# A change to a kernel

A Trainium2 kernel in raw Bass. Each change is traced through the code before it is run; then its result is given, and at the end why.

## The kernel

This version passes the check below. Parts that the changes do not touch are left out, as marked.

~~~python
from contextlib import ExitStack
import concourse.bass as bass
from concourse import mybir
F32 = mybir.dt.float32
F32R = mybir.dt.float32r
BF16 = mybir.dt.bfloat16
F16 = mybir.dt.float16
F8 = mybir.dt.float8e4
ALU = mybir.AluOpType
ACT = mybir.ActivationFunctionType
AX = mybir.AxisListType
P = 128
# ... lines 13 to 19 left out
        self.n, self.at, self.g, self.buf, self.live = n, at, g, n % 2, True
NO_PIECE = Piece(-1, 0, 0)
NO_PIECE.live = False
def pieces_of(sizes):
    return [Piece(n, sum(sizes[:n]), g) for n, g in enumerate(sizes)]
def wait(eng, sem, count):
    if count <= 0:
        return
    eng.wait_ge(sem, count)
def is_piece(k, n):
    return k.live and k.n == n
# ... lines 31 to 33 left out
def xattn_ffn_kernel(nc, x, ctx_in, W_diff, b_diff, ln_g, ln_b, W1, b1, W2, b2, Wf, bf, out):
    B, S, D = x.shape
    HID = W1.shape[0]
    HB = HID // P
    assert D == P and 2 * S == P
    T = B * S // P
    G = 4
    C = G * D
    NC = T // G
    chunks = pieces_of([G] * NC)
    pairs = pieces_of([G] * (NC - 1) + [2] * 2)
    pieces = pieces_of([G] * (NC - 1) + [2] * 2)
    NA, NP = len(pairs), len(pieces)
    EPW = 256
    x_d = x.rearrange("b s d -> (b s) d").rearrange("(t p) d -> p t d", p=P)
# ... lines 49 to 55 stand in the diff
        def sb(name, shape, dt=F32):
            return ctx.enter_context(nc.sbuf_tensor(name, shape, dt))
        def sem(name):
            return ctx.enter_context(nc.semaphore(name))
        bank = [ctx.enter_context(nc.psum_tensor(f"bank{i}", [P, 512], F32)) for i in range(8)]
        X = sb("X", [P, T * D])
        TQK = sb("TQK", [P, 2 * T * D])
        TQ = TQK[:, 0:T * D]
        TK = TQK[:, T * D:2 * T * D]
        F = sb("F", [P, T * D])
        PV = sb("PV", [P, T * (D + 1)])
        SUM = sb("SUM", [P, 2 * T])
        SUMQ, SUMK = SUM[:, 0:T], SUM[:, T:2 * T]
        NORM = sb("NORM", [P, 2 * T])
        RNORM = sb("RNORM", [P, 2 * T])
        GAINQ = sb("GAINQ", [P, T])
        GAINK = sb("GAINK", [P, T])
        HALFK = sb("HALFK", [P, T])
        SHIFT = sb("SHIFT", [P, T])
        NRATIO = sb("NRATIO", [P, T])
        LRATIO = sb("LRATIO", [P, T])
        VARF = NRATIO
# ... lines 78 to 85 left out
        b1c = sb("b1c", [P, HB])
        b1_raw = sb("b1_raw", [P, HB])
        W2T = sb("W2T", [P, HB * D])
# ... lines 89 to 92 left out
        bd_r, b2_r, g_r, b_r, bf_r = (rows[:, i * D:(i + 1) * D] for i in range(5))
# ... lines 94 to 98 left out
        b_col = sb("b_col", [P, 1])
        LN_c = sb("LN_c", [P, 4 * C])
        ctx_c = LN_c[:, 0:2 * C]
        q_c = sb("q_c", [P, 2 * C])
        vT_c = sb("vT_c", [P, 2 * C])
        diff_c, dT_c = q_c, vT_c
        lT_c = sb("lT_c", [P, 2 * C])
        E_c = sb("E_c", [P, 2 * C])
        hTh = sb("hTh", [P, 2 * C], F32R)
        hTl = sb("hTl", [P, 2 * C], F32R)
        xstat = sb("xstat", [P, 2 * G * 6])
        xmv = sb("xmv", [P, 2 * G * 2])
        xgap = sb("xgap", [P, 2 * G])
        xvar = sb("xvar", [P, 2 * G])
        xrstd = sb("xrstd", [P, 2 * G])
        nrden = sb("nrden", [P, 2 * G])
        sso = sb("sso", [P, 2 * G])
        ovar = sb("ovar", [P, 2 * G])
        orstd = sb("orstd", [P, 2 * G])
        hid_c = TQ[:, 0:2 * HB * C]
        h_c = (E_c[:, C:2 * C], q_c[:, C:2 * C])
        xq_c = ctx_c[:, 0:C // 2].bitcast(F8)
# ... lines 121 to 127 stand in the diff
        wq = [SUM[:, :], NORM[:, :], RNORM[:, :]]
        centre = E_c[:, D:2 * D]
        sel_raw = E_c[:, 2 * D:3 * D]
        VT_B, P_B = (bank[0], bank[7]), (bank[1], bank[2], bank[6])
        D_B, L_B, S_B, EP_B = bank[2], bank[3], (bank[4], bank[7]), (bank[5], bank[6], bank[1])
        M1_B, M2_B, HT_B, XQ_B, FF_B = (bank[2], bank[3], bank[7]), (bank[4], bank[1]), bank[0], bank[5], bank[6]
        def last_of(at):
            return [k for k in (at(5), at(4)) if k.live and (k.n >= XQ_HERE) == (k is at(4))]
        def chunk(t, k):
            return t[:, k.at * D:(k.at + k.g) * D]
# ... lines 138 to 144 stand in the diff
            return min(n, NC - 1)
        def tile(t, k, i):
            return t[:, k.buf * C + i * D:k.buf * C + (i + 1) * D]
        def hid(k, j):
            return hid_c[:, (k.buf * HB + j) * C:(k.buf * HB + j) * C + k.g * D]
        def m1_bank(k, j):
            return M1_B[(HB * k.n + j) % 3][:, 0:k.g * D]
        def ep_bank(k, i):
            return EP_B[(k.at + i) // 2 % 3]
        def tanh_both(k):
            return TQK[:, :].rearrange("p (s c) -> p s c", s=2)[:, :, k.at * D:(k.at + k.g) * D]
        def ln_both(k):
            return LN_c[:, :].rearrange("p (b s c) -> p b s c", b=2, s=2)[:, k.buf, :, 0:k.g * D]
        def ln_tile(side, k, i):
            at = (2 * k.buf + side) * C + i * D
            return LN_c[:, at:at + D]
        def tiles(ap):
            return ap.rearrange("p (t d) -> p t d", d=D)
        def of_tiles(t, k):
            return t[:, k.at:k.at + k.g]
        def per_tile(t, k, i):
            return t[:, k.at + i:k.at + i + 1]
        def all_tile(t, k, i, width=D):
            return t[:, (k.at + i) * width:(k.at + i + 1) * width]
        def over_tiles(row, g=G):
            return row.unsqueeze(1).broadcast_to([P, g, D])
# ... lines 171 to 175 left out
        wd_in, bd_in, rows_in, w_in, wf_in, consts = (
            sem("wd_in"), sem("bd_in"), sem("rows_in"), sem("w_in"), sem("wf_in"), sem("consts"))
        row_step, bd_ready, b1_ready = sem("row_step"), sem("bd_ready"), sem("b1_ready")
        br_in, sel_step, sel_ready, hl_step, bd_hl_ready = (
            sem("br_in"), sem("sel_step"), sem("sel_ready"), sem("hl_step"), sem("bd_hl_ready"))
        rows_ready, wd_ps, wd_sb, w_ps, w_sb = (
            sem("rows_ready"), sem("wd_ps"), sem("wd_sb"), sem("w_ps"), sem("w_sb"))
        b1_ps, w_done, wf_step, wf_q, wf_ps, wf_sb = (
            sem("b1_ps"), sem("w_done"), sem("wf_step"), sem("wf_q"), sem("wf_ps"), sem("wf_sb"),
            )
        bf_done = sem("bf_done")
        b2_added = [sem(f"b2_added{i}") for i in range(3)]
        bf_added = [sem(f"bf_added{i}") for i in range(3)]
        x_in = [sem(f"x_in{i}") for i in range(2)]
        ctx_sem = [sem(f"ctx_in{i}") for i in range(2)]
        x_bn, x_halves, x_terms = sem("x_bn"), sem("x_halves"), sem("x_terms")
        x_var, x_rstd, xb_ready = sem("x_var"), sem("x_rstd"), sem("xb_ready")
# ... lines 193 to 199 stand in the diff
        dT_ps, dT_sb, lT_ps, lT_sb = sem("dT_ps"), sem("dT_sb"), sem("lT_ps"), sem("lT_sb")
        s_ps, e_ready, ep_ps, rden, f_half = sem("s_ps"), sem("e_ready"), sem("ep_ps"), sem("rden"), sem("f_half")
        fvar_ready, feps_ready = sem("fvar_ready"), sem("feps_ready")
        h_ready, hT_ps, hi_ready, lo_ready = sem("h_ready"), sem("hT_ps"), sem("hi_ready"), sem("lo_ready")
        m1_ps, gelu_ready, m2_ps, o_ready = sem("m1_ps"), sem("gelu_ready"), sem("m2_ps"), sem("o_ready")
        fln_ready, frstd, ovar_ready, oeps_ready, orstd_ready = (
            sem("fln_ready"), sem("frstd"), sem("ovar_ready"), sem("oeps_ready"), sem("orstd_ready"))
        xn_ready, x1_ready, x1_bn, x1_halves, x1_terms, x1_var, x1_rstd = (
            sem("xn_ready"), sem("x1_ready"), sem("x1_bn"), sem("x1_halves"), sem("x1_terms"), sem("x1_var"),
            sem("x1_rstd"))
        xq_ready, xqT_ps, xqT_sb, ff_ps, r16_ready, y_ready = (
            sem("xq_ready"), sem("xqT_ps"), sem("xqT_sb"), sem("ff_ps"), sem("r16_ready"), sem("y_ready"))
        xq16_ready, xqT_in = sem("xq16_ready"), [sem(f"xqT_in{i}") for i in range(2)]
        stored, w1u_sb, wt_sb = sem("stored"), sem("w1u_sb"), sem("wt_sb")
        CONSTS = 8
        W_AT = 6
        block = ctx.enter_context(nc.Block())
        @block.sync
        def _(sp):
            def load(k):
                wait(sp, tanh_k, k.n - 1)
                wait(sp, vT_ps, k.n - 1)
                sp.dma_start(tiles(buf(ctx_c, k)), ctx_d[:, k.at:k.at + k.g]).then_inc(ctx_sem[k.buf], 16)
                wait(sp, x_var, k.n - 1)
                sp.dma_start(tiles(chunk(X, k)), x_d[:, k.at:k.at + k.g]).then_inc(x_in[k.buf], 16)
            for k in chunks[0:5]:
# ... lines 226 to 228 left out
            load(chunks[5])
            sp.dma_start(W2_raw, W2).then_inc(w_in, 16)
            load(chunks[6])
            sp.dma_start(g_col[:, :], ln_g.unsqueeze(1), allow_slow_non_contiguous=True).then_inc(w_in, 16)
            sp.dma_start(b_col[:, :], ln_b.unsqueeze(1), allow_slow_non_contiguous=True).then_inc(w_in, 16)
            sp.dma_start(b1_raw[:, :], b1.rearrange("(j p) -> p j", p=P),
                         allow_slow_non_contiguous=True).then_inc(w_in, 16)
            for k in chunks[7:]:
                load(k)
            for row, vec in ((b2_r, b2), (g_r, ln_g), (bf_r, bf)):
                sp.dma_start(row, vec.unsqueeze(0).broadcast_to([P, D])).then_inc(rows_in, 16)
            sp.wait_ge(bd_hl_ready, 1)
            sp.dma_start(Wf_raw, Wf).then_inc(wf_in, 16)
            def phase3(at):
                for k in last_of(at):
                    sp.wait_ge(y_ready, k.n + 1)
                    sp.dma_start(out_d[:, k.at:k.at + k.g], tiles(chunk(F, k))).then_inc(stored, 16)
                k = at(3)
                if k.live and k.n < XQ_HERE:
                    sp.wait_ge(xq16_ready, k.n + 1)
                    wait(sp, ff_ps, k.n - 1)
                    sp.dma_start_transpose(tiles(buf(xqT_c, k)), buf(xq16_c, k)).then_inc(xqT_in[k.buf], 16)
            run_steps(pieces, 4, phase3)
            sp.wait_ge(stored, 16 * NP)
        @block.gpsimd
        def _(pool):
            pool.memset(ident[:, :], 0.0).then_inc(consts, 1)
            pool.wait_ge(consts, 1)
            pool.affine_select(out=ident[:, :], in_=ident[:, :], compare_op=ALU.not_equal, fill=1.0,
                               base=0, pattern=[[-1, P]], channel_multiplier=1).then_inc(consts, 1)
            pool.memset(pow_c[:, :], -0.5).then_inc(consts, 1)
            pool.wait_ge(consts, 3)
            pool.tensor_scalar(centre, ident[:, :], -1.0 / D, None, ALU.add).then_inc(consts, 1)
            pool.memset(eps_c[:, :], LN_EPS).then_inc(consts, 1)
# ... lines 263 to 268 stand in the diff
                    pool.wait_ge(x_var, k.n + 1)
# ... lines 270 to 311 stand in the diff
                pool.dma_start(tiles(chunk(F, k)), over_tiles(b2_r, k.g), accum_op=ALU.add).then_inc(b2_added[k.n % 3], 16)
            pool.wait_ge(rows_ready, 1)
            add_b2(pieces[0])
            n = [0]
            def link(ins):
                n[0] += 1
                ins.then_inc(wf_step, 1)
                pool.wait_ge(wf_step, n[0])
            pool.wait_ge(wf_in, 16)
            link(pool.tensor_scalar(wq[0], Wf_raw, E4M3FN_MAX, -E4M3FN_MAX, ALU.min, ALU.max))
            link(pool.tensor_scalar(wq[1], wq[0], E4M3_SAFE, -E4M3_SAFE, ALU.min, ALU.max))
            link(pool.tensor_copy(Wf8[:, :], wq[1], saturate=False))
            link(pool.tensor_copy(wq[1], Wf8[:, :]))
            link(pool.tensor_scalar(wq[2], wq[0], 0.5, None, ALU.mult))
            link(pool.tensor_copy(Wf8[:, :], wq[2], saturate=False))
            link(pool.tensor_copy(wq[2], Wf8[:, :]))
            link(pool.tensor_scalar(wq[2], wq[2], 2.0, None, ALU.mult))
            link(pool.tensor_tensor(wq[0], wq[0], wq[0], ALU.mult))
            link(pool.tensor_scalar(wq[0], wq[0], E4M3_SAFE * E4M3_SAFE, None, ALU.is_gt))
            link(pool.tensor_tensor(wq[2], wq[2], wq[1], ALU.subtract))
            link(pool.tensor_tensor(wq[2], wq[2], wq[0], ALU.mult))
            pool.tensor_tensor(wq[1], wq[1], wq[2], ALU.add).then_inc(wf_q, 1)
            def out_power(k):
                pool.wait_ge(ovar_ready, k.n + 1)
                wait(pool, xn_ready, k.n - 1)
                pool.tensor_tensor(buf(ovar, k, G), buf(sso, k, G), eps_c[:, 0:k.g], ALU.add).then_inc(oeps_ready, 1)
# ... lines 338 to 340 left out
            def x1_power(x1):
                pool.wait_ge(x1_var, x1.n + 1)
                wait(pool, xq_ready, x1.n - 1)
                pool.tensor_tensor(buf(xrstd, x1, G), buf(xvar, x1, G), pow_c[:, 0:x1.g],
                                   ALU.pow).then_inc(x1_rstd, 1)
            def add_bf(x1):
                pool.wait_ge(xq_ready, x1.n + 1)
                if x1.n < BF_HERE:
                    pool.dma_start(tiles(chunk(F, x1)), over_tiles(bf_r, x1.g),
                                   accum_op=ALU.add).then_inc(bf_added[x1.n % 3], 16)
                else:
                    pool.tensor_tensor(tiles(chunk(F, x1)), tiles(chunk(F, x1)), over_tiles(bf_r, x1.g),
                                       ALU.add).then_inc(bf_done, 1)
            def norm_power(v):
                pool.wait_ge(fvar_ready, v.n + 1)
                two = slice(pieces[v.n // 2 * 2].at, v.at + v.g)
                cols = two.stop - two.start
                pool.tensor_tensor(VARF[:, two], VARF[:, two], eps_c[:, 0:cols], ALU.add).then_inc(feps_ready, 1)
                pool.wait_ge(feps_ready, v.n // 2)
                pool.tensor_tensor(RSTDF[:, two], VARF[:, two], pow_c[:, 0:cols], ALU.pow).then_inc(frstd, 1)
# ... lines 361 to 383 left out
        def _(act):
            act.dma_start(Wd_raw, W_diff).then_inc(wd_in, 16)
            act.dma_start(bd_r, b_diff.unsqueeze(0).broadcast_to([P, D])).then_inc(bd_in, 16)
            act.dma_start(b_r, ln_b.unsqueeze(0).broadcast_to([P, D])).then_inc(br_in, 16)
            act.wait_ge(wd_ps, 1)
            act.activation(WdT[:, :], bank[6][:, 0:D], ACT.Copy).then_inc(wd_sb, 1)
            def phase1(at):
                k = at(0)
                if k.live:
                    act.wait_ge(ctx_sem[k.buf], 16 * (k.n // 2 + 1))
                    for i in range(k.g):
                        last = act.activation(all_tile(TK, k, i), tile(ctx_c, k, i), ACT.Tanh,
                                              accum_out=per_tile(SUMK, k, i))
                    last.then_inc(tanh_k, 1)
                    act.wait_ge(vT_ps, k.n + 1)
                    wait(act, P_ps, k.n - 1)
                    act.activation(buf(vT_c, k), VT_B[k.buf][:, 0:k.g * D], ACT.Copy).then_inc(vT_sb, 1)
                k = at(1)
                if k.live:
                    act.wait_ge(P_ps, k.n + 1)
                    if is_piece(k, 0):
                        act.wait_ge(consts, CONSTS)
                    act.activation(pv_chunk(k), tiles(P_B[k.n % 3][:, 0:k.g * D]), ACT.Copy).then_inc(P_sb, 1)
                k = at(2)
                if k.live:
                    act.wait_ge(q_ready, k.n + 1)
                    for i in range(k.g):
                        last = act.activation(all_tile(TQ, k, i), all_tile(F, k, i), ACT.Tanh,
                                              accum_out=per_tile(SUMQ, k, i))
                    last.then_inc(tanh_q, 1)
                if is_piece(k, W_AT + 2):
                    act.wait_ge(w1u_sb, 1)
                    act.wait_ge(w_in, 16 * 5)
                    act.activation(W1h[:, :], W1u, ACT.Identity, scale=g_col[:, 0:1]).then_inc(w_sb, 1)
            run_steps(chunks, 2, phase1)
            act.preload_act_table_set("natural_log_exp_and_others")
            def upper_half(h):
                act.wait_ge(hT_ps, h.n + 1)
                wait(act, m1_ps, HB * (h.n - 1))
                act.activation(buf(hTh, h), HT_B[:, 0:h.g * D], ACT.Copy).then_inc(hi_ready, 1)
            def gelu(m, j):
                act.wait_ge(m1_ps, HB * m.n + (j + 1))
                if j == 0:
                    wait(act, m2_ps, m.n - 1)
                act.activation(hid(m, j), m1_bank(m, j), ACT.Gelu, bias=b1c[:, j:j + 1]).then_inc(gelu_ready, 1)
            def squares(k):
                act.wait_ge(f_half, (k.at + k.g) // 2)
                for i in range(k.g):
                    last = act.activation(all_tile(TK, k, i), all_tile(F, k, i), ACT.Square,
                                          scale=float(D) ** -0.5, accum_out=per_tile(VARF, k, i))
# ... lines 434 to 441 stand in the diff
                last.then_inc(kpart_act, 1)
            def phase2(at):
                k = at(0)
                if k.live:
                    wait(act, lr_ready, k.n - 1)
                    wait(act, lr_pool, wholes(k.n - 1))
# ... lines 448 to 456 stand in the diff
                    wait(act, ep_ps, k.n - 1)
                    act.activation(buf(E_c, k, G * S), S_B[k.buf][:, 0:k.g * S], ACT.Exp,
# ... lines 459 to 464 stand in the diff
                    upper_half(pieces[1])
                    gelu(pieces[0], 2)
                    squares(pieces[3])
                    gelu(pieces[0], 3)
                k = at(1)
                if k.live:
                    wait(act, s_ps, k.n - 1)
                    act.wait_ge(dT_ps, k.n + 1)
                    act.activation(buf(dT_c, k), D_B[:, 0:k.g * D], ACT.Copy).then_inc(dT_sb, 1)
                    act.wait_ge(lT_ps, k.n + 1)
                    act.activation(buf(lT_c, k), L_B[:, 0:k.g * D], ACT.Copy).then_inc(lT_sb, 1)
                k = at(-1)
                if k.live:
                    kparts(k)
                k = at(0)
                if k.n >= NA - 2 and k.live:
                    first = pieces[k.n - (NA - 2)]
                    squares(first)
                    act.wait_ge(fvar_ready, first.n + 1)
                    act.activation(of_tiles(VARF, first), of_tiles(VARF, first), ACT.Ln,
                                   bias=eps_c[:, 0:1]).then_inc(fln_ready, 1)
                    act.wait_ge(fln_ready, first.n + 1)
                    act.activation(of_tiles(RSTDF, first), of_tiles(VARF, first), ACT.Exp,
                                   scale=-0.5).then_inc(frstd, 1)
# ... lines 489 to 498 stand in the diff
                wait(act, y_ready, q.n - 1)
                act.activation(buf(r16_c, q), FF_B[:, 0:q.g * D], ACT.Copy).then_inc(r16_ready, 1)
            def out_squares(o):
                act.wait_ge(o_ready, o.n + 1)
                wait(act, oeps_ready, o.n - 1)
                for i in range(o.g):
                    last = act.activation(all_tile(TK, o, i), all_tile(F, o, i), ACT.Square,
                                          scale=float(D) ** -0.5,
                                          accum_out=sso[:, o.buf * G + i:o.buf * G + i + 1])
                last.then_inc(ovar_ready, 1)
            def phase3(at):
                h, m, o, c = at(0), at(1), at(2), at(3)
# ... lines 511 to 513 left out
                if is_piece(m, 1):
# ... lines 515 to 537 left out
            for q in pieces[XQ_HERE:]:
                act.wait_ge(xqT_ps, q.n - XQ_HERE + 1)
                wait(act, ff_ps, q.n - 1)
# ... lines 541 to 543 left out
        def _(dve):
            def centre_row(row, steps_before):
                n = steps_before
                dve.tensor_reduce(row_mean[:, :], row, AX.X, ALU.add).then_inc(row_step, 1)
                dve.wait_ge(row_step, n + 1)
                dve.tensor_scalar(row_mean[:, :], row_mean[:, :], 1.0 / D, None, ALU.mult).then_inc(row_step, 1)
                dve.wait_ge(row_step, n + 2)
                return dve.tensor_scalar(row, row, row_mean[:, :], None, ALU.subtract)
# ... lines 552 to 564 left out
            centre_row(bd_r, 0).then_inc(bd_ready, 1)
            dve.wait_ge(bd_ready, 1)
            split_row(bd_r, bd_hl[:, :], 0).then_inc(bd_hl_ready, 1)
            def stats_terms(k, taken, halves):
                st = xstat[:, k.buf * G * 6:(k.buf * G + k.g) * 6].rearrange("p (t s) -> p t s", s=6)
                mv = xmv[:, k.buf * G * 2:(k.buf * G + k.g) * 2].rearrange("p (t s) -> p t s", s=2)
                gap = buf(xgap, k, G)
                dve.wait_ge(taken, k.n + 1)
                dve.tensor_tensor(mv, st[:, :, 1:3], st[:, :, 4:6], ALU.add)
                dve.tensor_tensor(gap, st[:, :, 1], st[:, :, 4], ALU.subtract).then_inc(halves, 1)
            def stats_halves(k, halves, terms):
                mv = xmv[:, k.buf * G * 2:(k.buf * G + k.g) * 2].rearrange("p (t s) -> p t s", s=2)
                gap = buf(xgap, k, G)
                dve.wait_ge(halves, k.n + 1)
                dve.scalar_tensor_tensor(out=gap, in0=gap, scalar=0.25, in1=gap, op0=ALU.mult, op1=ALU.mult)
                dve.tensor_scalar(mv[:, :, 1], mv[:, :, 1], 1.0 / D, LN_EPS, ALU.mult, ALU.add)
                dve.tensor_scalar(mv[:, :, 0], mv[:, :, 0], 0.5, None, ALU.mult).then_inc(terms, 1)
            def stats_var(k, terms, done):
# ... lines 583 to 598 stand in the diff
                dve.tensor_tensor(NRATIO[:, cols], norm[:, 1], rnorm[:, 0], ALU.mult)
# ... lines 600 to 606 stand in the diff
                    dve.wait_ge(x_in[s.buf], 16 * (s.n // 2 + 1))
                    for i in range(s.g):
                        last = dve.bn_stats(xstat[:, (s.buf * G + i) * 6:(s.buf * G + i + 1) * 6], all_tile(X, s, i))
                    last.then_inc(x_bn, 1)
                if r.live:
                    dve.wait_ge(tanh_q, r.n + 1)
                    dve.wait_ge(pb_ps, r.n + 1)
                    dve.tensor_tensor(chunk(F, r), P_B[r.n % 3][:, 0:r.g * D], chunk(F, r), ALU.add).then_inc(pq_ready, 1)
                if is_piece(r, W_AT):
                    dve.wait_ge(w_ps, 1)
# ... lines 617 to 632 stand in the diff
                        m = (q.buf * G + i) * 2
# ... lines 634 to 645 stand in the diff
                                  ALU.mult).then_inc(h_ready, 1)
            def lower_half(h):
                dve.wait_ge(hi_ready, h.n + 1)
                dve.tensor_tensor(buf(hTl, h), HT_B[:, 0:h.g * D], buf(hTh, h).bitcast(F32),
                                  ALU.subtract).then_inc(lo_ready, 1)
# ... lines 651 to 658 stand in the diff
                                                        in1=tile(diff_c, k, i), op0=ALU.mult, op1=ALU.add)
                    last.then_inc(diff_ready, 1)
# ... lines 661 to 671 stand in the diff
                k = at(2)
                if is_piece(k, NA - 2):
                    lower_half(pieces[0])
                if k.live:
                    dve.wait_ge(ep_ps, k.n + 1)
                    for i in range(0, k.g, 2):
                        o = k.buf * G + i
                        last = dve.reciprocal(nrden[:, o:o + 2],
                                              ep_bank(k, i)[:, :].rearrange("p (t w) -> p t w", w=EPW)[:, :, D])
                    last.then_inc(rden, 1)
                    dve.wait_ge(rden, k.n + 1)
                    for i in range(k.g):
                        ep = ep_bank(k, i)[:, (i % 2) * EPW:(i % 2) * EPW + D]
                        last = dve.scalar_tensor_tensor(out=all_tile(F, k, i), in0=ep,
                                                        scalar=nrden[:, k.buf * G + i:k.buf * G + i + 1],
                                                        in1=all_tile(F, k, i), op0=ALU.mult, op1=ALU.add)
                        if i % 2 == 1:
                            last.then_inc(f_half, 1)
                if is_piece(k, NA - 2):
                    dve.wait_ge(frstd, 2)
                    dve.wait_ge(dT_ps, NA - 1)
# ... lines 693 to 700 stand in the diff
                dve.wait_ge(m2_ps, o.n + 1)
                dve.wait_ge(b2_added[o.n % 3], 16 * (o.n // 3 + 1))
                dve.tensor_tensor(chunk(F, o), M2_B[o.buf][:, 0:o.g * D], chunk(F, o), ALU.add).then_inc(o_ready, 1)
            def residual(x1):
                dve.wait_ge(orstd_ready, x1.n + 1)
                for i in range(x1.g):
                    last = dve.scalar_tensor_tensor(out=all_tile(F, x1, i), in0=all_tile(F, x1, i),
                                                    scalar=orstd[:, x1.buf * G + i:x1.buf * G + i + 1],
                                                    in1=g_r, op0=ALU.mult, op1=ALU.mult)
                last.then_inc(xn_ready, 1)
                dve.wait_ge(xn_ready, x1.n + 1)
                dve.tensor_tensor(chunk(F, x1), chunk(X, x1), chunk(F, x1), ALU.add).then_inc(x1_ready, 1)
            def x1_moments(x1):
                dve.wait_ge(x1_ready, x1.n + 1)
                for i in range(x1.g):
                    at_i = x1.buf * G + i
                    last = dve.bn_stats(xstat[:, at_i * 6:at_i * 6 + 6], all_tile(F, x1, i))
                last.then_inc(x1_bn, 1)
            def quantise(q):
                wait(dve, xq16_ready, min(q.n - 1, XQ_HERE))
                wait(dve, xqT_ps, q.n - 1 - XQ_HERE)
                dve.wait_ge(x1_rstd, q.n + 1)
                for i in range(q.g):
                    m = (q.buf * G + i) * 2
                    last = dve.tensor_scalar(tile(xq_c, q, i), all_tile(F, q, i), xmv[:, m:m + 1],
                                             xrstd[:, q.buf * G + i:q.buf * G + i + 1],
                                             ALU.subtract, ALU.mult, saturate=False)
                last.then_inc(xq_ready, 1)
            def result(y):
# ... lines 730 to 734 left out
                dve.tensor_tensor(chunk(F, y), buf(r16_c, y), chunk(F, y), ALU.add).then_inc(y_ready, 1)
            def x1_stats(x1):
                x1_moments(x1)
                wait(dve, x1_rstd, x1.n - 1)
# ... lines 739 to 759 left out
            dve.wait_ge(xb_ready, NC)
# ... lines 761 to 774 left out
        def _(pe):
            pe.wait_ge(consts, CONSTS)
            pe.wait_ge(wd_in, 16)
            pe.matmul(bank[6][:, 0:D], Wd_raw, centre, start=True, stop=True).then_inc(wd_ps, 1)
            def phase1(at):
                k = at(0)
                if k.live:
                    pe.wait_ge(ctx_sem[k.buf], 16 * (k.n // 2 + 1))
                    wait(pe, vT_sb, k.n - 1)
# ... lines 784 to 787 left out
                if k.live:
                    if is_piece(k, 0):
                        pe.wait_ge(wd_sb, 1)
                    pe.wait_ge(vT_sb, k.n + 1)
                    wait(pe, pq_ready, k.n - 2)
# ... lines 793 to 796 left out
                k = at(2)
                if k.live:
                    if is_piece(k, 0):
                        pe.wait_ge(bd_hl_ready, 1)
                        pe.wait_ge(sel_ready, 1)
                    pe.wait_ge(P_sb, k.n + 1)
                    pe.matmul(P_B[k.n % 3][:, 0:k.g * D], sel[:, :], over_tiles(bd_hl[:, :], k.g), start=False, stop=True,
                              skip_group_check=True).then_inc(pb_ps, 1)
                if is_piece(k, W_AT):
                    pe.wait_ge(w_in, 16 * 5)
                    for j in range(HB):
                        pe.transpose(bank[3][:, j * D:(j + 1) * D], W1_raw[:, j * D:(j + 1) * D], ident[:, :])
                        last = pe.matmul(bank[4][:, j * D:(j + 1) * D], W2_raw[:, j * D:(j + 1) * D], centre,
                                         start=True, stop=True)
                    last.then_inc(w_ps, 1)
            run_steps(chunks, 2, phase1)
            pe.wait_ge(wt_sb, 1)
            for j in range(HB):
                last = pe.matmul(bank[5][:, j:j + 1], W1u[:, j * D:(j + 1) * D], b_col[:, :], start=True, stop=True)
            last.then_inc(b1_ps, 1)
            def turn_h(h):
                pe.wait_ge(h_ready, h.n + 1)
                wait(pe, lo_ready, h.n)
                wait(pe, hi_ready, h.n)
                for i in range(h.g):
                    last = pe.transpose(HT_B[:, i * D:(i + 1) * D], h_c[h.buf][:, i * D:(i + 1) * D], ident[:, :])
                last.then_inc(hT_ps, 1)
            def mlp1(m, j):
                if j == 0:
                    pe.wait_ge(hi_ready, m.n + 1)
                    pe.wait_ge(lo_ready, m.n + 1)
                wait(pe, gelu_ready, HB * m.n + (j - 2))
                ps = m1_bank(m, j)
                w_hi, w_lo = W1h[:, j * P:(j + 1) * P], W1l[:, j * P:(j + 1) * P]
                pe.matmul(ps, w_hi, buf(hTh, m), start=True, stop=False)
                pe.matmul(ps, w_hi, buf(hTl, m), start=False, stop=False)
                pe.matmul(ps, w_lo, buf(hTh, m), start=False, stop=True).then_inc(m1_ps, 1)
            def mlp2(m, j):
                if j == 0:
                    wait(pe, o_ready, m.n - 1)
                pe.wait_ge(gelu_ready, HB * m.n + (j + 1))
                for i in range(m.g):
                    last = pe.matmul(M2_B[m.buf][:, i * D:(i + 1) * D], hid(m, j)[:, i * D:(i + 1) * D],
                                     W2T[:, j * D:(j + 1) * D], start=(j == 0 and i == 0), stop=(j == HB - 1),
                                     skip_group_check=True)
                if j == HB - 1:
                    last.then_inc(m2_ps, 1)
            def phase2(at):
# ... lines 845 to 850 stand in the diff
                        o = (i % 2) * EPW
                        if i % 2 == 0:
                            wait(pe, f_half, (k.at + i) // 2 - 2)
                        for b in range(2):
                            rows_b = slice(b * S, (b + 1) * S)
                            last = pe.matmul(ep_bank(k, i)[rows_b, o:o + D + 1],
                                             buf(E_c, k, G * S)[rows_b, i * S:(i + 1) * S],
                                             all_tile(PV, k, i, D + 1)[rows_b, :], start=True, stop=True)
                    last.then_inc(ep_ps, 1)
                if is_piece(k, NA - 1):
                    mlp1(pieces[0], 2)
                    turn_h(pieces[1])
                k = at(1)
                if k.live:
                    pe.wait_ge(dT_sb, k.n + 1)
                    pe.wait_ge(lT_sb, k.n + 1)
                    wait(pe, e_ready, k.n - 1)
                    for i in range(k.g):
                        for b in range(2):
                            rows_b = slice(b * S, (b + 1) * S)
# ... lines 871 to 873 left out
                if is_piece(k, NA - 1):
                    mlp1(pieces[0], 0)
                    mlp1(pieces[0], 1)
                k = at(0)
                if k.live:
                    pe.wait_ge(diff_ready, k.n + 1)
                    pe.wait_ge(diff_pool, wholes(k.n + 1))
                    wait(pe, dT_sb, k.n)
                    for i in range(k.g):
                        last = pe.transpose(D_B[:, i * D:(i + 1) * D], tile(diff_c, k, i), ident[:, :])
                    last.then_inc(dT_ps, 1)
                    pe.wait_ge(lr_ready, k.n + 1)
                    pe.wait_ge(lr_pool, wholes(k.n + 1))
                    wait(pe, lT_sb, k.n)
# ... lines 888 to 894 stand in the diff
                h, m, q = at(0), at(1), at(4)
                if m.live and m.n > 0:
                    mlp1(m, 0)
                    mlp1(m, 1)
                if h.live and h.n > 1:
                    turn_h(h)
                if is_piece(m, 1):
                    pe.wait_ge(f_half, T // 2)
                    pe.wait_ge(wf_q, 1)
                    pe.transpose(XQ_B[:, 0:D], wq[1], ident[:, :]).then_inc(wf_ps, 1)
                if is_piece(q, 0):
                    pe.wait_ge(wf_sb, 1)
                if q.live and q.n >= XQ_HERE:
                    pe.wait_ge(xq_ready, q.n + 1)
                    wait(pe, xqT_sb, q.n - XQ_HERE)
# ... lines 910 to 925 left out
                if q.live:
                    wait(pe, r16_ready, q.n)
# ... lines 928 to 950 left out
~~~

## The check

Each version is built for the chip and then run in the instruction-level simulator with its race detector on. The run must end, and the outputs must be finite and agree with the reference within bounds. A version can fail by a data race, a semaphore race, a deadlock, NaN or inf, wrong values, a read of memory that it has not written, or a refusal by the build. The simulator fills memory that was never written with NaN and refuses most reads of bytes that still belong to an earlier tile.

## Change 1, to the kernel above

~~~diff
--- before.py
+++ after.py
@@ -49,7 +49,8 @@
     ctx_d = ctx_in.rearrange("b s d -> (b s) d").rearrange("(t p) d -> p t d", p=P)
     out_d = out.rearrange("b s d -> (b s) d").rearrange("(t p) d -> p t d", p=P)
     EARLY = 2
-    NORMS = NC - 2
+    NORM_CUTS = (0, 4, 8, 12, NC)
+    LRATIOS = NORM_CUTS[-2]
     BF_HERE = NP - 3
     XQ_HERE = NP - 3
     with ExitStack() as ctx:
@@ -121,7 +122,7 @@
         xqT_c = ctx_c[:, C:2 * C].bitcast(BF16)
         xq16_c = LN_c[:, 3 * C:4 * C].bitcast(BF16)
         r16_c = LN_c[:, 2 * C:3 * C].bitcast(F16)
-        qpart_c = RNORM[:, :]
+        qpart_c = E_c[:, C:C + D]
         Wd_raw = E_c[:, 0:D]
         W1_raw, W1u = LN_c[:, 2 * C:2 * C + HB * D], LN_c[:, 3 * C:3 * C + HID]
         W2_raw = lT_c[:, 0:HID]
@@ -138,7 +139,10 @@
         def buf(t, k, width=C):
             return t[:, k.buf * width:k.buf * width + k.g * width // G]
         def by_act(k):
-            return k.g // 2
+            return k.g // 2 if k.n > 0 else 0
+        def wait_norms(eng, k):
+            if k.live and k.n in NORM_CUTS:
+                eng.wait_ge(norms, NORM_CUTS.index(k.n) + 1)
         def by_dve(k):
             return 3 if k.g == G else k.g
         def wholes(n):
@@ -193,7 +197,8 @@
         q_ready, pb_ps, pq_ready = sem("q_ready"), sem("pb_ps"), sem("pq_ready")
         tanh_k, tanh_q = sem("tanh_k"), sem("tanh_q")
         vT_ps, vT_sb, P_ps, P_sb = sem("vT_ps"), sem("vT_sb"), sem("P_ps"), sem("P_sb")
-        norm_step, halfk_ready, norms, lratio = sem("norm_step"), sem("halfk_ready"), sem("norms"), sem("lratio")
+        norm_sum, norm_inv, halfk_ready, norms, lratio = (
+            sem("norm_sum"), sem("norm_inv"), sem("halfk_ready"), sem("norms"), sem("lratio"))
         kpart, kpart_act, ln_ready, diff_ready, lr_ready = (
             sem("kpart"), sem("kpart_act"), sem("ln_ready"), sem("diff_ready"), sem("lr_ready"))
         qpart, diff_pool, lnq_pool, lr_pool = sem("qpart"), sem("diff_pool"), sem("lnq_pool"), sem("lr_pool")
@@ -263,6 +268,10 @@
             pool.tensor_copy(ident8[:, :], ident[:, :], saturate=False).then_inc(consts, 1)
             pool.memset(half_c[:, :], TANH_SHIFT).then_inc(consts, 1)
             pool.memset(PV[:, :].rearrange("p (t w) -> p t w", w=D + 1)[:, :, D:D + 1], -1.0).then_inc(consts, 1)
+            def add_to_x(k):
+                pool.wait_ge(q_ready, k.n + 1)
+                pool.tensor_tensor(tiles(chunk(X, k)), tiles(chunk(X, k)), over_tiles(b_r, k.g),
+                                   ALU.add).then_inc(xb_ready, 1)
             def phase1(at):
                 k = at(0)
                 if k.live:
@@ -270,42 +279,46 @@
                     wait(pool, q_ready, k.n - 1)
                     pool.tensor_tensor(buf(xrstd, k, G), buf(xvar, k, G), pow_c[:, 0:k.g], ALU.pow).then_inc(x_rstd, 1)
                 k = at(1)
-                if k.live:
-                    pool.wait_ge(q_ready, k.n + 1)
+                if k.live and k.n < NC - 1:
                     if is_piece(k, 0):
                         pool.wait_ge(br_in, 16)
-                    pool.tensor_tensor(tiles(chunk(X, k)), tiles(chunk(X, k)), over_tiles(b_r, k.g),
-                                       ALU.add).then_inc(xb_ready, 1)
+                    add_to_x(k)
             run_steps(chunks, 1, phase1)
+            def kparts(k):
+                wait(pool, dT_ps, k.n - 1)
+                wait_norms(pool, k)
+                for i in range(by_act(k), k.g):
+                    last = pool.tensor_scalar(tile(diff_c, k, i), all_tile(TK, k, i), per_tile(GAINK, k, i),
+                                              per_tile(SHIFT, k, i), ALU.mult, ALU.add)
+                last.then_inc(kpart, 1)
             def phase2(at):
                 k = at(0)
                 if k.live:
-                    wait(pool, dT_ps, k.n - 1)
-                    if is_piece(k, NORMS):
-                        pool.wait_ge(norms, 2)
-                    for i in range(by_act(k), k.g):
-                        last = pool.tensor_scalar(tile(diff_c, k, i), all_tile(TK, k, i), per_tile(GAINK, k, i),
-                                                  per_tile(SHIFT, k, i), ALU.mult, ALU.add)
-                    last.then_inc(kpart, 1)
+                    if k.n > 1:
+                        kparts(k)
                     if k.g == G:
                         i = G - 1
                         pool.wait_ge(kpart, k.n + 1)
-                        if is_piece(k, 0):
-                            pool.wait_ge(norms, 2)
                         pool.tensor_scalar(qpart_c, all_tile(TQ, k, i), per_tile(GAINQ, k, i), None,
                                            ALU.mult).then_inc(qpart, 1)
                         pool.wait_ge(qpart, k.n + 1)
                         pool.tensor_tensor(tile(diff_c, k, i), qpart_c, tile(diff_c, k, i),
                                            ALU.add).then_inc(diff_pool, 1)
+                        if is_piece(k, 0):
+                            kparts(pairs[1])
                         pool.wait_ge(ln_ready, k.n + 1)
                         if is_piece(k, 0):
                             pool.wait_ge(lratio, 1)
+                        if is_piece(k, LRATIOS):
+                            pool.wait_ge(lratio, 2)
                         pool.tensor_scalar(ln_tile(0, k, i), ln_tile(0, k, i), per_tile(LRATIO, k, i), None,
                                            ALU.add).then_inc(lnq_pool, 1)
                         pool.wait_ge(lnq_pool, k.n + 1)
                         pool.tensor_tensor(ln_tile(1, k, i), ln_tile(0, k, i), ln_tile(1, k, i),
                                            ALU.subtract).then_inc(lr_pool, 1)
-            pool.wait_ge(norms, 1)
+                if is_piece(k, NA - 2):
+                    add_to_x(chunks[NC - 1])
+            kparts(pairs[0])
             run_steps(pairs, 0, phase2)
             def add_b2(k):
                 pool.wait_ge(h_ready, k.n + 1)
@@ -434,8 +447,7 @@
                 last.then_inc(fvar_ready, 1)
             def kparts(k):
                 wait(act, dT_ps, k.n - 1)
-                if is_piece(k, NORMS):
-                    act.wait_ge(norms, 2)
+                wait_norms(act, k)
                 for i in range(by_act(k)):
                     last = act.activation(tile(diff_c, k, i), all_tile(TK, k, i), ACT.Identity,
                                           bias=per_tile(SHIFT, k, i), scale=per_tile(GAINK, k, i))
@@ -448,9 +460,9 @@
                     wait(act, lT_ps, k.n - 1)
                     act.activation(ln_both(k), tanh_both(k), ACT.Ln, bias=half_c[:, 0:1],
                                    scale=TANH_GAIN).then_inc(ln_ready, 1)
-                if is_piece(k, 0):
-                    act.wait_ge(norms, 2)
-                    act.activation(LRATIO[:, :], NRATIO[:, :], ACT.Ln).then_inc(lratio, 1)
+                if is_piece(k, LRATIOS - 2):
+                    act.wait_ge(norms, len(NORM_CUTS) - 1)
+                    act.activation(LRATIO[:, LRATIOS * G:], NRATIO[:, LRATIOS * G:], ACT.Ln).then_inc(lratio, 1)
                 k = at(2)
                 if k.live:
                     act.wait_ge(s_ps, k.n + 1)
@@ -459,6 +471,7 @@
                                    scale=-float(D) ** -0.5).then_inc(e_ready, 1)
                 if is_piece(k, NA - 1):
                     act.preload_act_table_set("gelu_and_others")
+                    act.wait_ge(b1_ready, 1)
                     gelu(pieces[0], 0)
                     gelu(pieces[0], 1)
                     squares(pieces[2])
@@ -489,10 +502,9 @@
                 if is_piece(at(2), NA - 2):
                     upper_half(pieces[0])
             act.wait_ge(w_done, 1)
-            act.wait_ge(b1_ready, 1)
             act.wait_ge(sel_ready, 1)
-            act.wait_ge(norms, 1)
-            kparts(pairs[0])
+            act.wait_ge(norms, len(NORM_CUTS) - 2)
+            act.activation(LRATIO[:, 0:LRATIOS * G], NRATIO[:, 0:LRATIOS * G], ACT.Ln).then_inc(lratio, 1)
             run_steps(pairs, 2, phase2)
             def rounded(q):
                 act.wait_ge(ff_ps, q.n + 1)
@@ -583,16 +595,22 @@
                 mv = xmv[:, k.buf * G * 2:(k.buf * G + k.g) * 2].rearrange("p (t s) -> p t s", s=2)
                 dve.wait_ge(terms, k.n + 1)
                 dve.tensor_tensor(buf(xvar, k, G), buf(xgap, k, G), mv[:, :, 1], ALU.add).then_inc(done, 1)
-            def take_norms(first, end, part):
-                cols, n = slice(first * G, end * G), 2 * part
-                sums, norm, rnorm = (t[:, :].rearrange("p (s t) -> p s t", s=2)[:, :, cols] for t in (SUM, NORM, RNORM))
-                dve.wait_ge(tanh_k, end)
-                dve.wait_ge(tanh_q, end)
+            def of_norms(part):
+                cols = slice(NORM_CUTS[part] * G, NORM_CUTS[part + 1] * G)
+                return cols, [t[:, :].rearrange("p (s t) -> p s t", s=2)[:, :, cols] for t in (SUM, NORM, RNORM)]
+            def norm_sums(part):
+                cols, (sums, norm, rnorm) = of_norms(part)
+                dve.wait_ge(tanh_k, NORM_CUTS[part + 1])
+                dve.wait_ge(tanh_q, NORM_CUTS[part + 1])
                 dve.tensor_scalar(norm, sums, TANH_GAIN, TANH_SHIFT * D + PROB_EPS,
-                                  ALU.mult, ALU.add).then_inc(norm_step, 1)
-                dve.wait_ge(norm_step, n + 1)
-                dve.reciprocal(rnorm, norm).then_inc(norm_step, 1)
-                dve.wait_ge(norm_step, n + 2)
+                                  ALU.mult, ALU.add).then_inc(norm_sum, 1)
+            def norm_inverses(part):
+                cols, (sums, norm, rnorm) = of_norms(part)
+                dve.wait_ge(norm_sum, part + 1)
+                dve.reciprocal(rnorm, norm).then_inc(norm_inv, 1)
+            def norm_gains(part):
+                cols, (sums, norm, rnorm) = of_norms(part)
+                dve.wait_ge(norm_inv, part + 1)
                 dve.tensor_scalar(HALFK[:, cols], rnorm[:, 1], TANH_SHIFT, None, ALU.mult).then_inc(halfk_ready, 1)
                 dve.tensor_scalar(GAINK[:, cols], rnorm[:, 1], -TANH_GAIN, None, ALU.mult)
                 dve.tensor_scalar(GAINQ[:, cols], rnorm[:, 0], TANH_GAIN, None, ALU.mult)
@@ -600,7 +618,8 @@
                 dve.wait_ge(halfk_ready, part + 1)
                 dve.scalar_tensor_tensor(out=SHIFT[:, cols], in0=rnorm[:, 0], scalar=TANH_SHIFT, in1=HALFK[:, cols],
                                          op0=ALU.mult, op1=ALU.subtract).then_inc(norms, 1)
-                dve.wait_ge(norms, part + 1)
+            def norm_part(r):
+                return NORM_CUTS.index(r.n) - 1 if r.live and r.n in NORM_CUTS[1:] else None
             def phase1(at):
                 s, q, r = at(0), at(1), at(3)
                 if s.live:
@@ -617,16 +636,21 @@
                     dve.tensor_copy(W1u, bank[3][:, :]).then_inc(w1u_sb, 1)
                 if is_piece(r, W_AT + 1):
                     dve.tensor_copy(W2T[:, :], bank[4][:, :]).then_inc(wt_sb, 1)
-                if is_piece(q, NC - 1):
+                if is_piece(r, W_AT + 4):
                     dve.wait_ge(w_sb, 1)
                     dve.scalar_tensor_tensor(out=W1l[:, :], in0=bank[3][:, :], scalar=g_col[:, 0:1],
                                              in1=W1h[:, :].bitcast(F32), op0=ALU.mult,
                                              op1=ALU.subtract).then_inc(w_done, 1)
+                part = norm_part(r)
+                if part is not None:
+                    norm_sums(part)
                 if s.live:
                     wait(dve, q_ready, s.n - 1)
                     stats_terms(s, x_bn, x_halves)
                     stats_halves(s, x_halves, x_terms)
                     stats_var(s, x_terms, x_var)
+                if part is not None:
+                    norm_inverses(part)
                 if q.live:
                     dve.wait_ge(x_rstd, q.n + 1)
                     for i in range(q.g):
@@ -634,12 +658,11 @@
                         last = dve.tensor_scalar(all_tile(F, q, i), all_tile(X, q, i), xmv[:, m:m + 1],
                                                  xrstd[:, q.buf * G + i:q.buf * G + i + 1], ALU.subtract, ALU.mult)
                     last.then_inc(q_ready, 1)
-                if is_piece(r, NORMS - 1):
-                    take_norms(0, NORMS, 0)
-                    dve.wait_ge(b1_ps, 1)
-                    dve.tensor_tensor(b1c[:, :], bank[5][:, 0:HB], b1_raw[:, :], ALU.add).then_inc(b1_ready, 1)
+                if part is not None:
+                    norm_gains(part)
             run_steps(chunks, 3, phase1)
-            take_norms(NORMS, NC, 1)
+            dve.wait_ge(b1_ps, 1)
+            dve.tensor_tensor(b1c[:, :], bank[5][:, 0:HB], b1_raw[:, :], ALU.add).then_inc(b1_ready, 1)
             def take_h(h):
                 wait(dve, hT_ps, h.n - 1)
                 dve.tensor_tensor(tiles(h_c[h.buf][:, 0:h.g * D]), tiles(chunk(F, h)), over_features(of_tiles(RSTDF, h), h.g),
@@ -651,8 +674,9 @@
             def phase2(at):
                 k = at(0)
                 if k.live:
-                    dve.wait_ge(kpart_act, k.n + 1)
+                    wait(dve, kpart_act, k.n)
                     dve.wait_ge(kpart, k.n + 1)
+                    wait_norms(dve, k)
                     for i in range(by_dve(k)):
                         last = dve.scalar_tensor_tensor(out=tile(diff_c, k, i), in0=all_tile(TQ, k, i),
                                                         scalar=per_tile(GAINQ, k, i),
@@ -661,11 +685,20 @@
                     dve.wait_ge(ln_ready, k.n + 1)
                     if is_piece(k, 0):
                         dve.wait_ge(lratio, 1)
+                    if is_piece(k, LRATIOS):
+                        dve.wait_ge(lratio, 2)
                     for i in range(by_dve(k)):
                         last = dve.scalar_tensor_tensor(out=ln_tile(1, k, i), in0=ln_tile(0, k, i),
                                                         scalar=per_tile(LRATIO, k, i), in1=ln_tile(1, k, i),
                                                         op0=ALU.add, op1=ALU.subtract)
                     last.then_inc(lr_ready, 1)
+                if is_piece(k, 1):
+                    norm_sums(len(NORM_CUTS) - 2)
+                    norm_inverses(len(NORM_CUTS) - 2)
+                    norm_gains(len(NORM_CUTS) - 2)
+                if is_piece(k, 2):
+                    dve.wait_ge(rows_in, 16 * 3)
+                    centre_row(b2_r, 2).then_inc(rows_ready, 1)
                 if is_piece(k, NA - 1):
                     dve.wait_ge(frstd, 1)
                     take_h(pieces[0])
@@ -693,8 +726,6 @@
                     take_h(pieces[1])
                 if is_piece(k, NA - 1):
                     lower_half(pieces[1])
-            dve.wait_ge(rows_in, 16 * 3)
-            centre_row(b2_r, 2).then_inc(rows_ready, 1)
             dve.wait_ge(pq_ready, NC)
             run_steps(pairs, 2, phase2)
             def output(o):
@@ -845,6 +876,9 @@
                 k = at(2)
                 if is_piece(k, NA - 2):
                     turn_h(pieces[0])
+                if is_piece(k, 0):
+                    pe.wait_ge(b1_ready, 1)
+                    pe.wait_ge(pq_ready, NC)
                 if k.live:
                     pe.wait_ge(e_ready, k.n + 1)
                     for i in range(k.g):
@@ -888,7 +922,7 @@
                     for i in range(k.g):
                         last = pe.transpose(L_B[:, i * D:(i + 1) * D], ln_tile(1, k, i), ident[:, :])
                     last.then_inc(lT_ps, 1)
-            pe.wait_ge(pq_ready, NC)
+            pe.wait_ge(pq_ready, NC - 2)
             pe.wait_ge(w_done, 1)
             run_steps(pairs, 2, phase2)
             def phase3(at):
~~~

### Trace

1. The diff in order:
- `NORM_CUTS = (0, 4, 8, 12, NC)` and `LRATIOS` replace `NORMS`.
- `qpart_c` moves from `RNORM` to `E_c[:, C:C + D]`.
- `by_act` returns 0 for piece 0, and `wait_norms` is new.
- `norm_step` splits into `norm_sum` and `norm_inv`.
- Pool: `add_to_x` and `kparts` become functions; the last X add moves into phase 2; lratio 2 is awaited at `LRATIOS`.
- ACT: `kparts` uses `wait_norms`; the LRATIO Ln is in two parts; the `b1_ready` wait moves next to the first gelu.
- DVE: the norms run in four parts, three in phase 1 and one in phase 2; W1l, b1c and the b2 centring move.
- PE: the `pq_ready` wait before phase 2 drops to NC - 2; full `pq_ready` and `b1_ready` waits precede the E@PV banks.

2. Sizes. G = 4, D = 128, C = 512. `pairs = pieces_of([G] * (NC - 1) + [2] * 2)`, so NA = NC + 1 and piece numbers run 0..NC. `chunks` run 0..NC-1. The value of NC is not printed; the cuts fit NC = 16 (pairs 0..16, chunks 0..15).

3. Does the new `qpart_c` overlap anything live? E_c is 1024 wide. `buf(E_c, k, G * S)` uses columns 0..511, and setup data uses 0..383. `qpart_c` is 512..639. `h_c[0]` is 512..1023, first written by `take_h(pieces[0])` on DVE at step NA - 1. The last qpart user is pair NC - 2 (g = 4). DVE has by then waited for kpart_act = NA - 1, behind ACT's dT_ps >= NA - 2, behind PE's `diff_pool` wait covering pair NC - 2. This one is ordered.

4. Are bank reuses safe with `pq_ready` at NC - 2? With NC = 16, P_B uses bank 6 for chunk 14, bank 1 for chunk 15 and bank 2 for chunk 13. Pair work first takes D_B = bank 2, so chunk 13 must be read: pq_ready >= 14, exactly the wait. Bank 6 is first taken by `ep_bank` at `at(2)`, piece 0, and bank 1 at piece 1, both after pq_ready >= NC. Bank 5 holds the b1 product, and `pe.wait_ge(b1_ready, 1)` precedes its reuse. Closed.

5. DVE phase 1 norm parts. At r.n = 4, part 0 waits tanh_k >= 4 and tanh_q >= 4, both possible since DVE already waited for tanh_q 5. Sums give norm_sum 1, inverses wait norm_sum 1 and give norm_inv 1, and gains wait norm_inv 1 and halfk_ready 1, then norms becomes 1. At r.n = 8, norms becomes 2; at r.n = 12, 3. `norm_part` never sees r.n = NC, because chunks stop at NC - 1. Part 3 runs in phase 2 at piece 1 and makes norms 4. The only printed increment is the one in `norm_gains`, so norms ends at 4.

6. LRATIO. ACT waits norms >= 3 before phase 2 and takes columns 0:48. At piece 10 it waits norms >= 4 and takes 48:. NRATIO is also VARF, but `squares` begins at pair NA - 2 with column 0, and consumers await lratio 2 at piece 12. No overlap there.

7. Piece 0 with no ACT part. Pool runs `kparts(pairs[0])` over range(0, 4), kpart = 1. ACT's `at(-1)` first handles piece 1, so kpart_act reaches k.n when piece k is done; DVE's `wait(dve, kpart_act, k.n)` matches. Pool makes pair 1's part inside step 0, kpart = 2, and pairs from 2 on in their own steps. No cycle at the start.

8. `wait_norms` by value: `if k.live and k.n in NORM_CUTS: eng.wait_ge(norms, NORM_CUTS.index(k.n) + 1)`.
- k.n = 0: index 0, waits 1.
- k.n = 4: waits 2.
- k.n = 8: waits 3.
- k.n = 12: index 3, waits 4, which step 5 supplies.
- k.n = 5 (middle): no wait.
- k.n = 16, the last pair: is it a member? `NORM_CUTS[4]` is NC = 16 and pair 16 exists, since the last full group is split into pairs 15 and 16 of two tiles. Index 4, so the wait is norms >= 5.

9. Can norms reach 5? The parts executed are 0, 1, 2 in phase 1 and `len(NORM_CUTS) - 2` = 3 once in phase 2, at `is_piece(k, 1)`. No printed line adds a fifth increment. The old code's final wait was for 2, with two `take_norms` calls. Omitted lines touch no renamed norm step that the diff shows.

10. Who reaches the wait? ACT in phase 2 at step 15 calls `kparts(k)` with `k = at(-1)`, piece 16: live, so `act.wait_ge(norms, 5)`. Pool at step 16 calls `kparts(k)` since k.n > 1, same wait. DVE at step 16 waits kpart_act >= 16, whose last increment ACT never makes. PE at step 16 then waits for e_ready 15, which ACT never reaches. All stop and stores never finish. For any NC above 12 the last pair is numbered NC, so the result does not depend on 16 exactly.

11. Other moves: W1l at r.n = 10 follows ACT's w_sb at its piece 8; `centre_row(b2_r, 2)` runs at piece 2 and pool reads rows_ready after phase 2; Pool's last X add has q_ready met. None produces an earlier failure.

12. The weighing: banks, qpart_c and the four norm parts are ordered on the printed lines. The certain fault is the wait for norms >= 5 against a maximum of 4, met on every schedule at the last pair. The forecast is a hang near the end of phase 2.

Verdict before the run: it deadlocks (chance of passing: 4 in 100).

### Result

The version failed with a data race.

~~~text
RaceCondition: Single-core race (core 0)
WRITE(LN_c) without proper synchronization with prior op READ(LN_c) which is PE instruction #154, but this WRITE is only synchronized with PE instructions through #151.
Prior Instruction I-3341 :  PE Matmult wait:S[wt_sb]>=1 out=[dt.float32@bank5_set:[[512, 128], [1, 1]]] in=[dt.float32@b_col_set:[[1, 128], [1, 1]], dt.float32@LN_c_set+1536:[[2048, 128], [1, 128]]] start_tensor_calc=True stop_tensor_calc=True tile_size=(128, 128) tile_position=(0, 0) 
Current Instruction I-996 : ACT Activation out=[dt.float32@LN_c_set+1024:[[2048, 128], [1, 1024]]] in=[dt.float32@TQK_set+512:[[16384, 128], [8192, 2], [1, 512]], dt.float32@half_c_set:[[1, 128], [1, 1]], 0.499, 0] func=ActivationFunctionType.Ln  update:S[ln_ready]++1
~~~

## Trying a fix

PE #154 is the j = 0 product into bank5: it reads W1u, LN_c from 3 * C = 1536. ACT I-996 is pair 1's Ln, which fills LN_c from 1024 for 1024 columns. For pair 1 the lr_ready, lr_pool and lT_ps counts are 0, and w_done, w_sb and vT_ps do not cover products issued after PE's phase 1. The old b1_ready wait before phase 2 covered them; the change moved it to the first gelu. ACT must wait for b1_ps before its first LN_c buffer 1 write; b1_ready can stay at gelu, where b1c is read. Separately, the row of 16384 gives T = 64, NC = 16, so trace steps 8 to 10 hold: pair 16 matches the end mark of NORM_CUTS and asks for norms 5 of 4. Only part starts may match.

~~~diff
--- before.py
+++ after.py
@@ -142,5 +142,5 @@
             return k.g // 2 if k.n > 0 else 0
         def wait_norms(eng, k):
-            if k.live and k.n in NORM_CUTS:
+            if k.live and k.n in NORM_CUTS[:-1]:
                 eng.wait_ge(norms, NORM_CUTS.index(k.n) + 1)
         def by_dve(k):
@@ -503,4 +503,5 @@
                     upper_half(pieces[0])
             act.wait_ge(w_done, 1)
+            act.wait_ge(b1_ps, 1)
             act.wait_ge(sel_ready, 1)
             act.wait_ge(norms, len(NORM_CUTS) - 2)
~~~

b1_ps is raised by the last bias product, so all W1u reads precede every Ln of phase 2. Behind PE's phase 1 those products wait only for `wt_sb`, which DVE raises in phase 1, and all that the phase 1 work of PE and DVE needs from ACT is raised before ACT reaches this wait, so the wait closes no cycle. Pair 16 needs columns 62 and 63, already covered by norms 4, awaited at pair 12. The remaining risk is another lost ordering from the earlier W1l, b1c or b2 moves, through aliases in left-out lines; a pass is likely. Chance of passing: 82 in 100.

The patched version passed the check.

The run confirms that, with both edits, the race is gone and the program ends; it was not run on a chip. Neither edit was run alone, so the hang at pair 16 rests on the count. The patch cures the race and keeps the change's moves. Its wait also holds the LRATIO and pair 0 Ln, which never touch `W1u`, so it gives up their overlap with the b1 products; just before pair 1's Ln would do.

## Why change 1 failed

The deciding rule, from the Trainium skill's architecture overview, is that engines run independently and only semaphores order them. Before the change, ACT's `b1_ready` wait ahead of phase 2 protected these lines indirectly: DVE raised it only after waiting for `b1_ps`. A chip has the same unordered overwrite, which can corrupt `b1c` when ACT gets ahead; the version was not run on a chip.

The trace in hindsight. Step 11 was false: "None produces an earlier failure." Step 1 listed that "the `b1_ready` wait moves next to the first gelu", but no step asked what the wait had guarded on ACT. Step 4 treated `b1_ready` only as cover for bank 5 on PE. Laying out `W1u` against `ln_both` for buffer 1, then listing ACT's waits before pair 1, would have shown the race.

Step 12 ranked the hang first, though pair 1's Ln comes far before the last pair. The arithmetic of steps 8 to 10 stands. That hang was not seen in a run, because the race was reported first and the patched version removes both, the hang with `NORM_CUTS[:-1]`.

To carry over. When a wait is moved later on one engine, list every read and write that engine makes between the old and new places, and check each against the accesses to the same bytes, aliases included, that the wait had covered indirectly. Check also the increments it makes there, since other engines may have relied on the wait through them.
